# A change to a kernel

A Trainium2 kernel in raw Bass for eight cores. Each change is traced through the code before it is run; then its result is given, and at the end why.

## The inputs

From the reference program:

~~~python
kernel_name = 'mk_xattn_ffn_d2_seqx_r8_2c94a7'
~~~

The reference program's inputs, by name, type and shape, before any split over the cores:

~~~text
x: float32 [32, 128, 128]
ctx_1024: float32 [32, 128, 128]
L0_xattn_Wq: float32 [128, 128]
L0_xattn_bq: float32 [128]
L0_xattn_Wk: float32 [128, 128]
L0_xattn_bk: float32 [128]
L0_xattn_Wv: float32 [128, 128]
L0_xattn_bv: float32 [128]
L0_xattn_Wo: float32 [128, 128]
L0_xattn_bo: float32 [128]
L0_ffn_clip_x: float32 [1]
L0_ffn_clip_down: float32 [1]
L0_ffn_w_gate: float32 [352, 128]
L0_ffn_w_up: float32 [352, 128]
L0_ffn_w_down: float32 [128, 352]
L1_xattn_Wq: float32 [128, 128]
L1_xattn_Wk: float32 [128, 128]
L1_xattn_Wv: float32 [128, 128]
L1_xattn_bv: float32 [128]
L1_xattn_Wo: float32 [128, 128]
L1_xattn_bo: float32 [128]
L1_ffn_gate_w: float32 [16, 128]
L1_ffn_expert_bias: float32 [16]
L1_ffn_w1: float32 [16, 128, 128]
L1_ffn_w2: float32 [16, 128, 128]
L1_ffn_w3: float32 [16, 128, 128]
L1_ffn_sw1: float32 [128, 128]
L1_ffn_sw2: float32 [128, 128]
L1_ffn_sw3: float32 [128, 128]
~~~

## The kernel

This version passes the check below. Parts that the changes do not touch are left out, as marked.

~~~python
from contextlib import ExitStack, contextmanager
import concourse.bass as bass
from concourse import mybir
F32 = mybir.dt.float32
F16 = mybir.dt.float16
BF16 = mybir.dt.bfloat16
ALU = mybir.AluOpType
ACT = mybir.ActivationFunctionType
AX = mybir.AxisListType
P = 128
B = 32
S = 128
D = 128
# ... lines 14 to 18 left out
CT = CB * S
# ... lines 20 to 22 left out
OB = B // CORES
# ... lines 24 to 27 left out
E = 16
# ... lines 29 to 43 left out
def span(n, size):
    return slice(n * size, (n + 1) * size) if isinstance(n, int) else bass.ds(n * size, size)
def pipeline(stages, count):
    deepest = max(lag for lag, _ in stages)
# ... lines 48 to 51 left out
def build(nc, x, ctxT, w, consts, outT):
    ds = bass.ds
    with ExitStack() as top:
# ... lines 55 to 83 left out
        HL = sb("HL", [P, 2, 4, CT], F16)
# ... lines 85 to 98 left out
        PS = top.enter_context(nc.psum_tensor("PS", [P, 8 * 512], F32))
        bank = [PS[:, n * 512:(n + 1) * 512] for n in range(8)]
# ... lines 101 to 117 left out
        def finish_root(dve, batches, step):
            r, v, n = RSTD[:, batches], VAR[:, batches], NWS[:, batches]
            dve.wait_ge(step, 2)
            nc.vector.tensor_tensor(n, r, r, ALU.mult).then_inc(step, 1)
            dve.wait_ge(step, 3)
            nc.vector.scalar_tensor_tensor(n, n, -0.5, v, ALU.mult, ALU.mult).then_inc(step, 1)
            dve.wait_ge(step, 4)
            nc.vector.scalar_tensor_tensor(r, n, 1.5, r, ALU.add, ALU.mult).then_inc(step, 1)
            dve.wait_ge(step, 5)
        EARLY, FINAL = slice(0, OB - 1), slice(OB - 1, OB)
        early_root, final_root = sem("early_root_moe"), sem("final_root_moe")
        early_root0, final_root0 = sem("early_root_L0"), sem("final_root_L0")
        ffn_root = sem("root_after_ffn")
        ALL = slice(0, OB)
        def own_power(pool, step):
            pool.wait_ge(step, 1)
            nc.gpsimd.tensor_tensor(RSTD[:, :], VAR[:, :], CONST[:, 1, :], ALU.pow).then_inc(step, 1)
        q_hi, q_lo, k_hi, k_lo = range(4)
        RING_V = 3
        V_SLOT1 = NC % RING_V
        def k_stores(scratch, u):
            rows = scratch.rearrange("(m n d) t -> m d n t", n=3, d=DK)
            return [(rows[:, :, n, :], HL[:, u, part, :]) for n, part in ((0, k_hi), (2, k_hi), (1, k_lo))]
        def q_stores(scratch, u):
            rows = scratch.rearrange("(m n d) t -> m d n t", n=3, d=DK)
            return [(rows[:, :, n, :], HL[:, u, part, :]) for n, part in ((0, q_hi), (1, q_hi), (2, q_lo))]
        def k_loads(scratch, u):
            return [(KP[u][0:MROW, :, :], scratch.rearrange("(g r) t -> r g t", g=NG))]
        def q_loads(scratch, u):
            rows = scratch.rearrange("(g h r) t -> h r g t", g=NG, h=HG)
            step = MROW // HG
            return [(QD[u][step * h:step * (h + 1), :, h, :], rows[h]) for h in range(HG)]
        K_PIECE, V_PIECE, XT_PIECE, Q_PIECE = range(4)
        WEIGHTS_FROM = B - 1
# ... lines 152 to 158 stand in the diff
            nb = B if first else OB
            chunks = nb // CB
            TL = 3 if first else OB
            if first:
                PIECES = [(p - 9, 0, p) for p in range(4)]
                PIECES += [(0, 1, V_PIECE)]
                PIECES += [(step, 1, p) for step, p in enumerate((K_PIECE, XT_PIECE, Q_PIECE))]
                PIECES += [(4 * c + p - 5, c, p) for c in range(2, chunks) for p in range(4)]
                PIECES += [(4 * chunks + p - 5, chunks, p) for p in (K_PIECE, V_PIECE)]
            else:
                PIECES = []
            order = {(c, p): n for n, (_, c, p) in enumerate(PIECES)}
            at_step = {}
            for step, c, p in PIECES:
                at_step.setdefault(step, []).append((c, p))
            LOWS = [(c, p) for _, c, p in PIECES if p in (K_PIECE, Q_PIECE)]
            low_order = {cp: n for n, cp in enumerate(LOWS)}
            START = -12 if first else 0
            HALVES = [slice(n * CT // 2, (n + 1) * CT // 2) for n in range(2)]
            stats_step = {}
            for b in range(nb if first else 0):
                stats_step.setdefault(b - 12 if b < CB else b - 11 if b < 2 * CB else b - 8 if b < 3 * CB else b - LEAD, []).append(b)
            LAST = nb + TL + 3
            X_BY_ACT, X_BY_SP = (-9, -7), (2, 6, 10, 14)
            FFN_LOAD_STEPS = (17, 18, 20, 21, 22, 24, 25, 26)
            def load_x(eng, n):
                eng.dma_start(X[:, CB * n:CB * (n + 1), :],
                              x[CB * n:CB * (n + 1)].rearrange("b s d -> s b d")).then_inc(x_in[n], 16)
            def max_bank(b, half):
                if not first and (b, half) == (nb - 1, 1):
                    return 4
                return 2 * half if b < TL else 0
            def piece_bank(c, p):
                if first and (c, p) == (1, V_PIECE):
# ... lines 193 to 198 left out
            with ExitStack() as own:
# ... lines 200 to 210 left out
                if first:
# ... lines 212 to 215 left out
                    W_PARTS = [slice(0, 5), slice(5, 9), slice(9, 13), slice(13, E)]
                    W_HALVES = [slice(0, 9 * D), slice(9 * D, n_w)]
# ... lines 218 to 224 left out
                piece_mm, kept, low = (sem(f"{n}_{t}") for n in ("piece_mm", "piece_kept", "low_made"))
                stored_q = [sem(f"q_stored{u}_{t}") for u in range(2)]
                prob_in = [sem(f"probs_operands_loaded{u}_{t}") for u in range(2)]
                s_mm, maxed = sem(f"scores_ready_{t}"), sem(f"maxima_taken_{t}")
                m_turned, m_kept = sem(f"maxima_turned_{t}"), sem(f"maxima_kept_{t}")
                m_in = [sem(f"maxima_row_loaded{u}_{t}") for u in range(2)]
# ... lines 231 to 250 left out
                with nc.Block() as block:
                    @block.sync
                    def _(sp):
                        def load_ctx(c):
                            if c >= 2:
                                sp.wait_ge(piece_mm, max(order[c - 2, K_PIECE], order[c - 2, V_PIECE]) + 1)
                            col = c % NC
                            sp.dma_start(CX[:, c % 2, :], ctxT[:, col * CT:(col + 1) * CT]).then_inc(cx_in[c % 2], 16)
                        def store(c, piece, stores, done):
                            if first:
                                sp.wait_ge(kept, order[c, piece] + 1)
                            else:
                                sp.wait_ge(kept, 4)
                            for n, (dst, src) in enumerate(stores):
                                if n == len(stores) - 1:
                                    if first:
                                        sp.wait_ge(low, low_order[c, piece] + 1)
                                    else:
                                        sp.wait_ge(low, 2)
                                sp.dma_start(dst, src).then_inc(done, 16)
# ... lines 271 to 274 left out
                        def load_k(c):
                            u = q_slot(c)
                            sp.wait_ge(stored_k[u], 48 * (c // 2 + 1))
                            if c < 2:
                                sp.wait_ge(rows_set[c], 1)
                            else:
                                sp.wait_ge(st_mm, ((c - 1) * CB) * NG)
                            for dst, src in k_loads(k_scratch[u], u):
                                sp.dma_start(dst, src).then_inc(prob_in[u], 16)
                        def load_q(c):
                            u = q_slot(c)
                            sp.wait_ge(stored_q[u], 48 * (c // 2 + 1))
                            if first and c < 2:
                                sp.wait_ge(zeroed[c], 1)
                            elif first:
                                sp.wait_ge(st_mm, ((c - 1) * CB) * NG)
                            for dst, src in q_loads(q_scratch[u], u):
                                sp.dma_start(dst, src).then_inc(prob_in[u], 16)
                        if first:
                            for n in range(2):
                                load_x(sp, n)
                                load_ctx(n)
                        for s in range(START, LAST):
# ... lines 298 to 312 left out
                            if first and s in X_BY_SP:
                                load_x(sp, 2 + len(X_BY_ACT) + X_BY_SP.index(s))
                            if first and s in FFN_LOAD_STEPS:
                                dst, src = ffn_loads[FFN_LOAD_STEPS.index(s)]
                                sp.dma_start(dst, src).then_inc(ffn_in, 16)
                        if first:
                            load_k(chunks)
                            u = q_slot(chunks)
                            sp.wait_ge(prob_in[u], 16 * (NPROB * (chunks // 2) + 1))
                    @block.gpsimd
                    def _(pool):
# ... lines 324 to 328 left out
                        def normalise(which, moments, aggregated, c, out, done):
                            b = slice(c * CB, (c + 1) * CB)
# ... lines 331 to 403 left out
                        else:
# ... lines 405 to 408 left out
                            for part in range(2):
                                e = slice(part * E // 2, (part + 1) * E // 2)
# ... lines 411 to 413 left out
                    @block.tensor
                    def _(pe):
# ... lines 416 to 440 left out
                        def scores(b, half):
                            c = b // CB
                            u, tok = q_slot(c), slice(b % CB * S, (b % CB + 1) * S)
# ... lines 444 to 456 left out
                            for k in range(2):
                                rows = slice(R * (2 * half + k), R * (2 * half + k + 1))
                                ins = nc.tensor.matmul(bank[at + k], HL[rows, u, q_hi, tok], KD[rows, u, :, tok],
                                                       start=first, stop=True, tile_position=(rows.start, 0))
                            ins.then_inc(s_mm, 1)
                        def scores_T(b, g):
                            c = b // CB
                            u, tok = q_slot(c), slice(b % CB * S, (b % CB + 1) * S)
# ... lines 465 to 528 left out
                        if first:
                            pe.wait_ge(const_made, 1)
                            warm(WARM_START)
                            pe.wait_ge(packed_in, 16 * len(packed_loads))
                        else:
                            warm(WARM_L1)
                            for n, half in enumerate(HALVES):
# ... lines 536 to 539 left out
                                warm(WARM_STEP)
# ... lines 541 to 544 left out
                        for s in range(START, LAST):
# ... lines 546 to 552 left out
                            elif first and 0 <= s < TL:
                                warm(WARM_FILL, bank[4][:, 3 * P:4 * P])
                            if not first and alive(s):
                                warm(WARM_STEP)
# ... lines 557 to 560 left out
                            if not first and o == nb:
                                warm(WARM_TAIL, bank[5][:, 0:P])
# ... lines 563 to 572 left out
                            if first and 0 < s < TL:
                                warm(WARM_FILL, bank[4][:, 3 * P:4 * P])
# ... lines 575 to 578 left out
                            if first and s in (-8, -7):
                                warm(WARM_PIECE)
# ... lines 581 to 591 left out
                            if not first and o >= nb - 1:
                                warm(2 * WARM_TAIL if s == LAST - 1 else WARM_TAIL, bank[5][:, 0:P])
                    @block.scalar
                    def _(act):
                        def keep_piece(c, p):
# ... lines 597 to 600 left out
                            if p == XT_PIECE:
                                ins = nc.scalar.copy(XNT[:, u, :], src)
                            if p in (K_PIECE, Q_PIECE):
# ... lines 604 to 611 left out
                                ins = nc.scalar.activation(HL[:, u, part, :], src, ACT.Identity,
                                                           bias=bqk[:, weights, bias:bias + 1])
                            if p == V_PIECE:
# ... lines 615 to 619 left out
                                ins = nc.scalar.copy(VR[:, slot, :, :, 0:DK].rearrange("p b h d -> p (b h) d"),
                                                     src.rearrange("p (m d) -> p m d", d=DK))
                            ins.then_inc(kept, 1)
                        def spread_second_k():
                            act.wait_ge(kept, order[1, K_PIECE] + 1)
                            for h in range(HG):
                                ins = nc.scalar.activation(KD[:, 1, h, :], HL[:, 1, k_hi, :], ACT.Copy,
# ... lines 627 to 636 left out
                        def store_maxima(b):
                            u, tok = q_slot(b // CB), slice(b % CB * S, (b % CB + 1) * S)
# ... lines 639 to 643 left out
                        def keep_out_T(b):
                            act.wait_ge(pv, 2 * b + 2)
                            wait(act, turned, b - 1)
                            nc.scalar.copy(OT[:, b % 2, :], bank[4][:, 0:2 * S]).then_inc(ot_kept, 1)
                        def keep_out_F(b):
                            act.wait_ge(of_turned, b + 1)
                            wait(act, proj, b - 1)
                            nc.scalar.copy(OF[:, b % 2, :], bank[7][:, 0:S]).then_inc(of_kept, 1)
# ... lines 652 to 662 left out
                        else:
                            for n, half in enumerate(HALVES):
                                act.wait_ge(piece_mm, n + 1)
                                nc.scalar.copy(XNT[:, 0, half], bank[5 + n][:, 0:CT // 2]).then_inc(kept, 1)
                            for n, half in enumerate(HALVES):
                                act.wait_ge(piece_mm, 2 + n + 1)
                                nc.scalar.activation(HL[:, 0, q_hi, half], bank[4 + n][:, 0:CT // 2], ACT.Identity,
                                                     bias=bqk[:, 1, 0:1]).then_inc(kept, 1)
                            nc.scalar.activation(CMX[:, 0:1], onesf[:, 0:1], ACT.Exp)
                        for s in range(START, LAST):
# ... lines 673 to 690 left out
                            if first and s == 1:
                                act.wait_ge(biases_mm, 1)
                                nc.scalar.copy(BO[:, :, :], bank[7][:, 0:2 * D]).then_inc(biases_made, 1)
# ... lines 694 to 703 left out
                    @block.vector
                    def _(dve):
# ... lines 706 to 712 left out
                        def make_low(c, p):
# ... lines 714 to 717 left out
                            nc.vector.scalar_tensor_tensor(HL[:, u, part + 1, :], piece_bank(c, p), bqk[:, weights, bias:bias + 1],
                                                           HL[:, u, part, :], ALU.add, ALU.subtract).then_inc(low, 1)
                        def spread_k(c):
# ... lines 721 to 724 left out
                            for h in range(HG):
                                ins = nc.vector.tensor_scalar(KD[:, u, h, :], HL[:, u, k_hi, :], head_mask[:, h:h + 1],
# ... lines 727 to 774 left out
                        else:
                            normalise_own()
                            for n, half in enumerate(HALVES):
                                dve.wait_ge(kept, 2 + n + 1)
                                nc.vector.scalar_tensor_tensor(HL[:, 0, q_lo, half], bank[4 + n][:, 0:CT // 2], bqk[:, 1, 0:1],
                                                               HL[:, 0, q_hi, half], ALU.add, ALU.subtract).then_inc(low, 1)
# ... lines 781 to 895 left out
        def warm(matmuls, at=bank[7][:, 3 * P:4 * P]):
            for _ in range(matmuls):
                nc.tensor.matmul(at, onesf[:, :], onesf[:, :], start=True, stop=True)
# ... lines 899 to 956 left out
        def ffn_weights_tensor(pe):
# ... lines 958 to 966 left out
            warm(WARM_LAST, bank[6][:, 3 * P:4 * P])
        def ffn_weights_act(act):
            act.wait_ge(w_turned, 1)
            for k in range(2):
                nc.scalar.copy(WGT[:, k, :], bank[k][:, 0:INNER])
                nc.scalar.copy(WDT[:, k, :], bank[k][:, INNER:INNER + D])
            nc.scalar.copy(WDT[0:ROWS[-1], NI - 1, :], bank[5][0:ROWS[-1], 0:D])
            nc.scalar.copy(SDB[:, :], bank[5][:, D:2 * D])
        def ffn():
# ... lines 976 to 979 left out
            with ExitStack() as own:
# ... lines 981 to 995 left out
                PAIRS = slice(0, CB // 2), slice(CB // 2, CB)
# ... lines 997 to 1003 left out
                down, step = sem("down_mm"), sem("ffn_step")
# ... lines 1005 to 1018 left out
                def chunks_staged(stages):
                    for n in range(NC + max(lag for lag, _ in stages)):
# ... lines 1021 to 1023 left out
                with nc.Block() as block:
                    @block.vector
                    def _(dve):
# ... lines 1027 to 1092 left out
                        dve.wait_ge(down, 1)
# ... lines 1094 to 1105 left out
                    @block.gpsimd
                    def _(pool):
                        def clip(n):
                            if n:
                                pool.wait_ge(rounded, n + 2)
                                nc.gpsimd.tensor_scalar(QX[:, n % 2], QX[:, n % 2], MAGIC + QMAX, MAGIC - QMAX - 1.0,
                                                        ALU.min, ALU.max).then_inc(quant, 1)
                        def product(n):
                            m = n * NI + LAST_TILE
                            pool.wait_ge(up_kept, n + 1)
                            if n >= OWN + 2:
                                pool.wait_ge(maxed, n - 1)
                            rows = ROWS[LAST_TILE]
                            nc.gpsimd.tensor_tensor(hidden_of(n)[0:rows, LAST_TILE, :], UL[0:rows, n % 2, :],
                                                    SL[0:rows, m % RING, :], ALU.mult).then_inc(hid_last, 1)
                        chunks_staged([(0, clip), (MUL, product)])
                        part_power(pool, ALL, ffn_root)
                    @block.tensor
                    def _(pe):
                        def whole_amax(which, part, whole):
                            pe.wait_ge(part, 1)
                            nc.tensor.transpose(amax_bank[0:1, 0:P], AMX[:, which, 0:1], identf).then_inc(amax_row, 1)
                            pe.wait_ge(amax_top, which + 1)
                            nc.tensor.matmul(amax_bank[:, P:P + 1], onesf[0:1, :], AMX[0:1, which, 1:2],
                                             start=True, stop=True).then_inc(whole, 1)
                        def turn(n):
                            if n:
                                pe.wait_ge(quant, n)
                            if n >= 2:
                                pe.wait_ge(xq, n - 1)
                            for j in range(CB):
                                if n == 0 and j % 2 == 0:
                                    pe.wait_ge(first_quant, j // 2 + 1)
                                ins = nc.tensor.transpose(bank[6 + n % 2][:, j * S:(j + 1) * S], QX[:, n % 2, j, :], identf)
                            ins.then_inc(turned, 1)
                        def gate_up(*which):
                            def stage(n):
                                for i in which:
                                    m, rows = n * NI + i, ROWS[i]
                                    if i == 0:
                                        pe.wait_ge(xq, n + 1)
                                    if m >= 2:
                                        pe.wait_ge(silu, m - 1)
                                    nc.tensor.matmul(bank[m % 2][0:rows, :], WGT[:, 0, P * i:P * i + rows], XQ[:, n % 2, :],
                                                     start=True, stop=True).then_inc(gate_mm, 1)
                                    up_read(pe, m - RING)
                                    nc.tensor.matmul(up_bank[m % RING][0:rows, :], WGT[:, 1, P * i:P * i + rows],
                                                     XQ[:, n % 2, :], start=True, stop=True).then_inc(up_mm, 1)
                            return stage
# ... lines 1155 to 1160 stand in the diff
                        whole_amax(1, h_max, h_all)
                        warm(WARM_DOWN)
                        for n, i in enumerate(range(NI)):
                            pe.wait_ge((h_first, h_ints, h_first)[i], (1, 1, 2)[i])
                            for b in range(OB):
                                ins = nc.tensor.matmul(bank[b][:, 0:D], HQ[0:ROWS[i], i, b * S:(b + 1) * S],
                                                       WDT[0:ROWS[i], i, :], start=(n == 0), stop=(n == NI - 1))
                        ins.then_inc(down, 1)
                        warm(WARM_AFTER_DOWN)
                    @block.scalar
                    def _(act):
                        def round_input(n):
                            if n >= 2:
                                act.wait_ge(turned, n - 1)
                            xn = XOWN[:, :, :] if n < OWN else X[:, n * CB:(n + 1) * CB, :]
                            if n == 0:
                                nc.scalar.activation(QX[:, 0, PAIRS[0], :], xn[:, PAIRS[0], :], ACT.Copy, bias=MAGIC,
                                                     scale=INV[:, 0:1]).then_inc(rounded, 1)
                                nc.scalar.activation(QX[:, 0, PAIRS[1], :], xn[:, PAIRS[1], :], ACT.Copy, bias=MAGIC,
                                                     scale=INV[:, 0:1]).then_inc(rounded, 1)
                                return
                            nc.scalar.activation(QX[:, n % 2], xn, ACT.Copy, bias=MAGIC, scale=INV[:, 0:1]).then_inc(rounded, 1)
                        def integers(n):
                            act.wait_ge(turned, n + 1)
                            if n >= 2:
                                act.wait_ge(up_mm, (n - 1) * NI)
                            nc.scalar.activation(XQ[:, n % 2, :], bank[6 + n % 2], ACT.Copy, bias=-MAGIC).then_inc(xq, 1)
                        def gate_silu(*which):
                            def stage(n):
                                for i in which:
                                    m, rows = n * NI + i, ROWS[i]
                                    act.wait_ge(gate_mm, m + 1)
                                    product_done(act, m - RING)
                                    nc.scalar.activation(SL[0:rows, m % RING, :], bank[m % 2][0:rows, :], ACT.Silu,
                                                         scale=SWX[0:rows, i:i + 1]).then_inc(silu, 1)
                                    if i == LAST_TILE:
                                        act.wait_ge(up_mm, m + 1)
                                        product_done(act, m - 2 * NI)
                                        nc.scalar.copy(UL[0:rows, n % 2, :], up_bank[m % RING][0:rows, :]).then_inc(up_kept, 1)
                            return stage
                        nc.scalar.activation(RS[:, 0:1], onesf[:, 0:1], ACT.Silu)
                        act.wait_ge(x_scale, 1)
                        chunks_staged([(0, round_input), (MUL, gate_silu(0, 1)), (TURN, integers), (MUL, gate_silu(2))])
                        act.wait_ge(h_scale, 1)
                        for i in range(1, NI):
                            rows = HOWN[0:ROWS[i], i, :]
                            nc.scalar.activation(rows, rows, ACT.Copy, bias=MAGIC,
                                                 scale=RS[0:ROWS[i], i:i + 1]).then_inc(h_rounded, 1)
                        act.wait_ge(h_clipped, 1)
                        nc.scalar.activation(HQ[:, 1, :], HOWN[:, 1, :], ACT.Copy, bias=-MAGIC).then_inc(h_ints, 1)
        W1, W3, W2 = ([part[:, n * n_w:(n + 1) * n_w].rearrange("p (e i) -> p e i", i=D) for part in (w_hi, w_lo)]
                      for n in range(3))
        def moe():
            TOK = OB * S
            EN = E + 1
            SHARED = E
            AHEAD, DOWN_LAG = 7, 3
            GATE_UP_STEPS = (0, 1, 2, 4, 6, 8, 10, 12, 13, 15)
            RING = AHEAD + 2
            SLOTS = 4
            SPREAD_ROWS = P
# ... lines 1222 to 1227 stand in the diff
                def osb(name, shape, dt=F32):
                    return own.enter_context(nc.sbuf_tensor(name, shape, dt))
                XN = XOWN
                XT = osb("XTR", [P, TOK])
                XH, XL = osb("XHR", [P, TOK], F16), osb("XLR", [P, TOK], F16)
                T8 = osb("T8", [P, OB, 8])
                SC, SI, EX, EQ = (osb(n, [P, OB, E]) for n in ("SC", "SI", "EX", "EQ"))
                BI, CUT = osb("BI", [P, OB, E + TOPK]), osb("CUT", [P, OB, E + TOPK])
                CNT = osb("CNT", [P, OB])
                GG = osb("GG", [P, OB, 2 * E], F16)
                GT = osb("GT", [P, TOK], F16)
                identh = osb("identh", [P, P], F16)
                SL = osb("SLE", [P, 2, TOK])
                HU = osb("HU", [P, RING, TOK])
                HE = osb("HE", [P, SLOTS, TOK])
                HH, HL = (osb(n, [P, SLOTS, TOK], F16) for n in ("HH", "HLE"))
                YT = osb("YT", [P, TOK])
                xn, turned, x_kept, x_hi, x_lo = (sem(f"m_{n}") for n in ("normed", "turned", "xt_kept", "x_hi", "x_lo"))
                logits, chain, ex = sem("m_logits"), sem("router_chain"), sem("router_exp")
                gates, g_turned, g_kept = sem("gates"), sem("gates_turned"), sem("gates_kept")
                gate_mm, up_mm, spread, down = sem("e_gate_mm"), sem("e_up_mm"), sem("gates_spread"), sem("e_down_mm")
                silu, product, hid = sem("e_silu"), sem("e_product"), sem("e_hidden")
                hid_hi, hid_lo, hid_lo_dve = sem("e_hidden_hi"), sem("e_hidden_lo"), sem("e_hidden_lo_dve")
                yk, stored = sem("y_kept"), sem("out_stored")
                ident_made, padded_gates = sem("half_identity"), sem("gates_padded")
                full = [P, OB, E]
                ybank, gbanks, rbank = bank[4], (bank[5], bank[6]), bank[7]
                idle = bank[3][:, 0:P]
                xbanks = (bank[7], bank[6])
                def low_made(eng, j):
                    if j in BY_DVE:
                        eng.wait_ge(hid_lo_dve, BY_DVE.index(j) + 1)
                    else:
                        eng.wait_ge(hid_lo, by_pool.index(j) + 1)
                def hidden(j):
                    return HU[:, j % RING, :] if j == SHARED else HE[:, j % SLOTS, :]
                def make_low(engine, j):
                    return engine.tensor_tensor(HL[:, j % SLOTS, :], hidden(j), HH[:, j % SLOTS, :], ALU.subtract)
                with nc.Block() as block:
                    @block.tensor
                    def _(pe):
                        def matmul(out, weights, moving, first, last):
                            return nc.tensor.matmul(out, weights, moving, start=first, stop=last, skip_group_check=True)
                        def split_product(out, weights, e, hi, lo, first, last):
                            matmul(out, weights[0][:, e, :], hi, first, False)
                            matmul(out, weights[0][:, e, :], lo, False, False)
                            return matmul(out, weights[1][:, e, :], hi, False, last)
                        def gate_up(j):
# ... lines 1276 to 1278 left out
                            split_product(bank[k][:, :], W1, j, XH[:, :], XL[:, :], True, True).then_inc(gate_mm, 1)
                            if j >= 2:
                                pe.wait_ge(product, j - 1)
                            split_product(bank[2 + k][:, :], W3, j, XH[:, :], XL[:, :], True, True).then_inc(up_mm, 1)
# ... lines 1283 to 1309 left out
                            nc.tensor.matmul(gbanks[j % 2][:, :], SEL[0:SPREAD_ROWS, j, :], GT[0:SPREAD_ROWS, :],
                                             start=True, stop=True).then_inc(spread, 1)
                        def down_mm(j):
                            k = j % SLOTS
                            low_made(pe, j)
                            split_product(ybank[:, :], W2, j, HH[:, k, :], HL[:, k, :], False, j == EN - 1).then_inc(down, 1)
                        for b in range(OB):
                            nc.tensor.matmul(ybank[:, b * S:(b + 1) * S], X[:, b, :], identf, start=b == 0,
                                             stop=False, skip_group_check=True)
                        warm(WARM_HEAD, idle)
                        turn_x(0)
                        warm(WARM_HEAD, idle)
                        turn_x(1)
                        warm(WARM_HEAD, idle)
                        first_highs()
                        route(0)
                        route(1)
                        first_lows()
                        for j in range(1, AHEAD):
                            gate_up(j)
                        pe.wait_ge(gates, 1)
                        pe.wait_ge(ident_made, 1)
                        for b in range(OB):
                            ins = nc.tensor.matmul(rbank[0:2 * E, b * S:(b + 1) * S], GG[:, b, :], identh[:, :],
                                                   start=True, stop=True)
                        ins.then_inc(g_turned, 1)
                        for j in range(EN):
                            if j in (0, SHARED):
                                for n in gate_ups_at[j]:
                                    gate_up(n)
                            if j != SHARED:
                                spread_gates(j)
                            if 0 < j < SHARED:
                                for n in gate_ups_at[j]:
# ... lines 1344 to 1351 stand in the diff
                            act.wait_ge(gate_mm, j + 1)
                            if j >= 2:
                                act.wait_ge(product, j - 1)
                            nc.scalar.activation(SL[:, j % 2, :], bank[j % 2][:, :], ACT.Silu).then_inc(silu, 1)
                        def make_hi(j):
                            if j == SHARED:
                                act.wait_ge(product, j + 1)
                            else:
                                act.wait_ge(hid, j + 1)
                            if j >= SLOTS:
                                act.wait_ge(down, j - SLOTS + 1)
                            nc.scalar.copy(HH[:, j % SLOTS, :], hidden(j)).then_inc(hid_hi, 1)
                        nc.scalar.activation(YT[:, 0:1], onesf[:, 0:1], ACT.Silu)
                        for n, part in enumerate(PARTS):
                            act.wait_ge(turned, n + 1)
                            nc.scalar.copy(XH[:, part], xbanks[n][:, part]).then_inc(x_hi, 1)
                        for n, part in enumerate(PARTS):
                            act.wait_ge(x_lo, n + 1)
                            nc.scalar.copy(XT[:, part], xbanks[n][:, part]).then_inc(x_kept, 1)
                        for j in range(3):
                            make_silu(j)
                        act.wait_ge(ex, 1)
                        nc.scalar.activation(SI[:, :, :], SC[:, :, :], ACT.Silu).then_inc(ex, 1)
                        for j in range(3, AHEAD):
                            make_silu(j)
                        act.wait_ge(g_turned, 1)
                        nc.scalar.copy(GT[0:2 * E, :], rbank[0:2 * E, :]).then_inc(g_kept, 1)
                        for j in range(EN):
# ... lines 1380 to 1390 stand in the diff
                        nc.gpsimd.tensor_copy(identh[:, :], identf).then_inc(ident_made, 1)
                        if SPREAD_ROWS > 2 * E:
                            pool.wait_ge(ident_made, 1)
                            nc.gpsimd.memset(GT[2 * E:4 * E, :], 0.0).then_inc(padded_gates, 1)
                            nc.gpsimd.memset(GT[4 * E:, :], 0.0).then_inc(padded_gates, 1)
                        for j in by_pool:
                            pool.wait_ge(hid_hi, j + 1)
                            if j >= SLOTS:
                                pool.wait_ge(down, j - SLOTS + 1)
                            make_low(nc.gpsimd, j).then_inc(hid_lo, 1)
                    @block.vector
                    def _(dve):
                        count = [0]
                        def link(ins):
                            count[0] += 1
                            ins.then_inc(chain, 1)
                            dve.wait_ge(chain, count[0])
                        def make_product(j):
                            dve.wait_ge(up_mm, j + 1)
                            dve.wait_ge(silu, j + 1)
                            if j >= RING:
                                dve.wait_ge(hid, j - RING + 1)
                            nc.vector.tensor_tensor(HU[:, j % RING, :], bank[2 + j % 2][:, :], SL[:, j % 2, :],
                                                    ALU.mult).then_inc(product, 1)
                        def gate(j):
                            dve.wait_ge(product, j + 1)
                            if j >= SLOTS:
                                low_made(dve, j - SLOTS)
                            dve.wait_ge(spread, j + 1)
                            nc.vector.tensor_tensor(HE[:, j % SLOTS, :], HU[:, j % RING, :], gbanks[j % 2][:, :],
                                                    ALU.mult).then_inc(hid, 1)
                        def low_here(j):
                            dve.wait_ge(hid_hi, j + 1)
                            dve.wait_ge(down, j - SLOTS + 1)
# ... lines 1425 to 1470 left out
                        for j in range(EN - 1):
# ... lines 1472 to 1482 left out
def kernel(**inputs):
# ... lines 1484 to 1511 left out
    for core in range(CORES):
# ... lines 1513 to 1520 left out
    outT = nc.dram_tensor("outT", (D, OB * S), F32, kind="ExternalOutput").ap()
    consts = {k: aps.pop(k) for k in ("packed", "packedb")}
    build(nc, aps.pop("x"), aps.pop("ctxT"), aps, consts, outT)
    r = run_bass_kernel_spmd(nc, fed, core_ids=list(range(CORES)))
    own = [r.results[core]["outT"].T.reshape(OB, S, D) for core in range(CORES)]
    return np.ascontiguousarray(np.concatenate(own, 0))
~~~

## The check

Each version is built for the chip and then run in the instruction-level simulator with its race detector on. The run must end, and the outputs must be finite and agree with the reference within bounds. A version can fail by a data race, a semaphore race, a deadlock, NaN or inf, wrong values, a read of memory that it has not written, or a refusal by the build. The simulator fills memory that was never written with NaN and refuses most reads of bytes that still belong to an earlier tile.

## Change 1, to the kernel above

~~~diff
--- before.py
+++ after.py
@@ -152,7 +152,8 @@
         LEAD = 9
         WARM_PIECE = 5
         WARM_START, WARM_FILL, WARM_LAST, WARM_FFN, WARM_DOWN, WARM_L1, WARM_MOE = 20, 3, 13, 7, 7, 4, 5
-        WARM_AFTER_DOWN, WARM_STEP, WARM_TAIL, WARM_HEAD = 11, 1, 2, 2
+        WARM_AFTER_DOWN, WARM_STEP, WARM_TAIL, WARM_HEAD = 17, 1, 2, 2
+        WARM_MAXIMA = 15
         def layer(L):
             t = f"L{L}"
             first = L == 0
@@ -1155,6 +1156,7 @@
                         whole_amax(0, x_max, x_all)
                         warm(WARM_FFN)
                         chunks_staged([(MUL, gate_up(0, 1)), (TURN, turn), (MUL, gate_up(2))])
+                        warm(WARM_MAXIMA)
                         for m in range(NC * NI - RING, NC * NI):
                             up_read(pe, m)
                         pe.wait_ge(silu, NC * NI)
@@ -1222,6 +1224,7 @@
             BY_DVE = (EN - 2, EN - 1)
             by_pool = [j for j in range(EN) if j not in BY_DVE]
             PARTS = [slice(0, (OB - 1) * S), slice((OB - 1) * S, TOK)]
+            Y_HALVES = [slice(0, TOK // 2), slice(TOK // 2, TOK)]
             PART_BATCHES = [range(OB - 1), range(OB - 1, OB)]
             gate_ups_at = [[AHEAD + GATE_UP_STEPS.index(j)] if j in GATE_UP_STEPS else [] for j in range(EN)]
             with ExitStack() as own:
@@ -1344,8 +1347,13 @@
                                     gate_up(n)
                             if j >= DOWN_LAG:
                                 down_mm(j - DOWN_LAG)
-                        for j in range(EN - DOWN_LAG, EN):
+                        for j in range(EN - DOWN_LAG, EN - 1):
                             down_mm(j)
+                        j = EN - 1
+                        low_made(pe, j)
+                        for half in Y_HALVES:
+                            split_product(ybank[:, half], W2, j, HH[:, j % SLOTS, half], HL[:, j % SLOTS, half],
+                                          False, True).then_inc(down, 1)
                     @block.scalar
                     def _(act):
                         def make_silu(j):
@@ -1380,11 +1388,20 @@
                             for n in gate_ups_at[j]:
                                 make_silu(n)
                             make_hi(j)
+                        first_half, second_half = Y_HALVES
                         act.wait_ge(down, EN)
-                        nc.scalar.copy(YT[:, :], ybank[:, :]).then_inc(yk, 1)
+                        nc.scalar.copy(YT[:, first_half], ybank[:, first_half]).then_inc(yk, 1)
                         act.wait_ge(yk, 1)
-                        act.dma_start(outT, YT[:, :]).then_inc(stored, 16)
-                        act.wait_ge(stored, 16)
+                        act.dma_start(outT[:, first_half], YT[:, first_half]).then_inc(stored, 16)
+                        act.wait_ge(down, EN + 1)
+                        nc.scalar.copy(YT[:, second_half], ybank[:, second_half]).then_inc(yk, 1)
+                        act.wait_ge(stored, 32)
+                    @block.sync
+                    def _(sp):
+                        second_half = Y_HALVES[1]
+                        sp.wait_ge(yk, 2)
+                        sp.dma_start(outT[:, second_half], YT[:, second_half]).then_inc(stored, 16)
+                        sp.wait_ge(stored, 32)
                     @block.gpsimd
                     def _(pool):
                         part_power(pool, FINAL, final_root)
~~~

### Trace

1. The hunks, in order.
   - Constants: `WARM_AFTER_DOWN` goes from 11 to 17, and `WARM_MAXIMA = 15` is new.
   - FFN tensor queue: `warm(WARM_MAXIMA)` follows `chunks_staged`. It makes 15 writes to `bank[7][:, 3*P:4*P]`.
   - `moe`: `Y_HALVES` is two column slices of TOK.
   - MoE tensor queue: `down_mm(16)` is unrolled into two half products on `ybank` = `bank[4]`, each incrementing `down`.
   - MoE scalar queue: two copies of `ybank` into `YT`, increments on `yk`, and one DMA on `stored`.
   - MoE sync queue: a new block that waits for `yk`, issues the other DMA and waits for `stored`.

2. Names and sizes. `WARM_MAXIMA` is set in `build`, beside the constants that `ffn()` already uses, so the closure finds it. `HL[:, 0, q_hi, half]` over halves of CT and the `(D, OB * S)` output fit OB = 4 and S = 128, giving TOK = 512. The halves are 0:256 and 256:512. `SHARED = E = 16`, so EN = 17. No buffer is added.

3. Does the new FFN warm-up write a bank that another engine still reads? The printed users of bank 7 there are `turn(n)` for odd n and `integers(n)`, which reads `bank[6 + n % 2]`. Before the warm-up, the tensor queue has issued `gate_up` for the last chunk, whose i == 0 does `pe.wait_ge(xq, n + 1)`. That increment comes from the last `integers` copy, and the scalar queue is in order, so all reads of bank 7 are complete. `up_bank` and `amax_bank` are defined in left-out lines. The existing `warm(WARM_FFN)` and `warm(WARM_AFTER_DOWN)` use the same columns, but that does not establish where those two names lie. The write is to bank 7, and the printed readers of it are closed by `xq`.

4. Does raising `WARM_AFTER_DOWN` extend a conflict? Those matmuls target bank 7 after `down`, while the down results lie in `bank[b][:, 0:D]`, b = 0 to 3. These are different banks. Six more repetitions add no printed reader of bank 7.

5. `down` by hand. The main loop runs `down_mm(j - DOWN_LAG)` for j = 3..16, so down 0..13 give `down` = 14. The tail range is `range(14, 16)`, giving 16. Then j = 16: `low_made(pe, 16)` waits for `hid_lo_dve >= 2`. The first half raises `down` to 17 and the second to 18. Older waiters ask at most `j - SLOTS + 1` = 13 for j = 16, so none is disturbed by the extra count.

6. Are the half products legal and numerically whole? k is 16 % 4 = 0, and the slices `HH[:, 0, half]` and `HL[:, 0, half]` give 256 moving columns into 256 output columns. `first=False` means no bits are cleared, so both halves add to what has accumulated in `ybank`. The sums over hi·hi, hi·lo and lo·hi are the same per column as before. Setting the stop flag twice does nothing to the data: the Trainium skill's PSUM page says `last_mm` has no observable effect. Both values of `HH` and `HL` were complete before, because the DVE low for j = 16 waits for `hid_hi`.

7. The scalar tail, with its neighbour on the tensor queue. The tensor queue issues three matmuls for columns 0:256, the third with `.then_inc(down, 1)`, and then at once three more for columns 256:512. Nothing stands between them: the loop `for half in Y_HALVES` contains no wait. The scalar queue does `act.wait_ge(down, EN)`, value 17, and then `nc.scalar.copy(YT[:, first_half], ybank[:, first_half])`.

8. Does anything order that copy against the second-half matmuls? At `down` = 17 only the first half is known complete. The wait that proves the second half, `act.wait_ge(down, EN + 1)`, comes after the first copy. In the other direction, the tensor queue waits for neither `yk` nor any other scalar increment before its second half. The pair is therefore unordered both ways.

9. Is the pair a conflict, given disjoint columns? `ybank` is 512 fp32 columns, 2 KiB, exactly one bank. Both accesses cover all 128 partitions, since D = 128. The PSUM page of the Trainium skill says that a TensorE write and a ScalarE read in one bank and quadrant at once raise `PSUM_COLLISION` even at disjoint columns, and that guarding must be by bank. Its remedy of different quadrants does not apply here.

10. Could the overlap be avoided by timing? The first-half increment fires when its last matmul completes, and the next three 256-column matmuls are already queued behind it. They take several hundred nanoseconds even at the warm rate. The scalar copy starts after one semaphore wait, while the remaining matmuls are in progress. The overlap is the very purpose of the split. Elsewhere the printed code keeps such halves in separate banks: `xbanks = (bank[7], bank[6])`, and `bank[4 + n]` for `HALVES`.

11. The remaining places: the output. `yk` reaches 1 after the first copy, and ACT waits for it before its DMA. It reaches 2 after the second copy, which the sync queue awaits. The scalar copies complete in order, so 2 means both are done. The DMAs read disjoint columns of `YT` and write disjoint columns of `outT`.

12. `stored` is shared by two DMAs in flight. Partial counts from either could mix, but both queues wait only for 32, the sum of both full increments of 16. No smaller value is awaited, so the shared semaphore is unambiguous. Neither queue's wait for `stored` holds back the other's DMA: sync needs `yk` = 2, which needs `down` = 18, which the tensor queue reaches without waiting for the scalar tail. There is no cycle.

13. Weighing. Counts, shapes, output coverage and termination close. What stays open is bank 4: the first-half scalar read against the second-half tensor write, ordered by no semaphore and overlapping in time on the normal schedule. Numerically the columns are disjoint, so wrong values would not be the first sign in a simulator. A detector working by bank should report the conflict. The remaining doubt is whether it tracks bytes alone. The forecast is a PSUM bank conflict in the final expert's down product.

Verdict before the run: it fails with a data race (chance of passing: 16 in 100).

### Result

The version failed with a data race.

~~~text
PsumBankConflict: PSUM bank conflict (core 0): Activation READ(PS) and the earlier PE WRITE(PS) both use PSUM bank 4, partitions 0-31, and nothing orders them: the earlier instruction is PE instruction #1592 and engine Activation is only synchronized with PE instructions through #1589.
Prior Instruction I-5377 :  PE Matmult out=[dt.float32@PS_set+2304:[[4096, 128], [1, 256]]] in=[dt.float16@HH_set+256:[[2048, 128], [1, 256]], dt.float16@experts_lo_set+6400:[[6528, 128], [1, 128]]] start_tensor_calc=False stop_tensor_calc=True tile_size=(128, 128) tile_position=(0, 0)  update:S[e_down_mm]++1
Current Instruction I-5490 : ACT TensorCopy wait:S[e_down_mm]>=17 out=[dt.float32@YT_set:[[512, 128], [1, 256]]] in=[dt.float32@PS_set+2048:[[4096, 128], [1, 256]]]  update:S[y_kept]++1
~~~

## Trying a fix

Steps 8 and 9 found it. I-5490 waits for e_down_mm at 17, proving only PE #1589, and reads PS+2048, bank 4; I-5377, PE #1592, writes PS+2304 there. A first read waiting for 18 orders both, without another accumulator bank.

~~~diff
--- before.py
+++ after.py
@@ -1390,9 +1390,8 @@
                             make_hi(j)
                         first_half, second_half = Y_HALVES
-                        act.wait_ge(down, EN)
+                        act.wait_ge(down, EN + 1)
                         nc.scalar.copy(YT[:, first_half], ybank[:, first_half]).then_inc(yk, 1)
                         act.wait_ge(yk, 1)
                         act.dma_start(outT[:, first_half], YT[:, first_half]).then_inc(stored, 16)
-                        act.wait_ge(down, EN + 1)
                         nc.scalar.copy(YT[:, second_half], ybank[:, second_half]).then_inc(yk, 1)
                         act.wait_ge(stored, 32)
~~~

The tensor queue raises `down` to exactly 18 without waiting for the scalar tail, so the stronger wait ends and puts both copies after the last write of bank 4. The output stays in two halves on two queues; `yk` reaches 2 and `stored` 32. The longer warm-ups remain, and the left-out FFN banks are a small doubt, since the run had already reached the final product. A pass is very likely. Chance of passing: 93 in 100.

The patched version passed the check.

The run confirms that waiting for 18 cures the conflict on bank 4, not run on a chip, and that the check accepts the warm-ups and the halved output together; no hunk was tested alone. The patch gives up the overlap of the first copy with the second-half matmuls. The split product stays, but no printed wait uses 17 any more. The doubt about the FFN banks rested on left-out lines.

## Why change 1 failed

The columns are disjoint; the bank is not. The PSUM page of the Trainium skill gives the rule: two engines in one bank and quadrant collide even on disjoint columns. Before the change `down_mm(16)` made a single increment, so `act.wait_ge(down, EN)` covered every write to `ybank`. A chip would be harmed too if the two overlap: the page reports `PSUM_COLLISION` and mostly wrong data for the reader (not run).

The trace in hindsight. The forecast was right; steps 7 to 9 decided it. The recounts hold: 14 and 16 before the split, then 17 and 18; k = 0; 256 columns per half.

One sentence of step 5 is false: older waiters do not ask for at most 13, since `act.wait_ge(down, EN)` was there before the change and asks for 17. The extra count disturbs exactly that wait, because 17 now proves only the first half; step 7 takes it up correctly.

Step 3 leaves `up_bank` and `amax_bank` to left-out lines; the patched version keeps `warm(WARM_MAXIMA)` and the larger `WARM_AFTER_DOWN`, so the check accepts them. The result also settles the doubt in step 13: the detector reports by bank, though the bytes are disjoint. Steps 11 and 12, on the output halves and `stored`, concern lines that the patched version keeps; its pass agrees with them.

To carry over. When a PSUM result is split into column halves so that another engine can drain the first half early, check whether both halves lie in one bank: the drain must be ordered against every access that another engine makes to that bank in the quadrants it reads, not only against the writes to the columns it reads.
